# A change to a kernel

A Trainium2 kernel in Tile. Each change is traced through the code before it is run; then its result is given, and at the end why.

## The inputs

The reference program's inputs, by name, type and shape:

~~~text
x: float32 [16, 128, 256]
ctx_512: float32 [16, 128, 128]
itok_BxS2xS_0_7: int32 [16, 128, 128]
L0_attn_Wq: float32 [256, 256]
L0_attn_bq: float32 [256]
L0_attn_Wk: float32 [256, 256]
L0_attn_bk: float32 [256]
L0_attn_Wv: float32 [256, 256]
L0_attn_bv: float32 [256]
L0_attn_Wo: float32 [256, 256]
L0_attn_bo: float32 [256]
L0_xattn_proj_in: float32 [8, 512, 256]
L0_xattn_proj_out: float32 [8, 256, 512]
L0_ffn_weight: float32 [256, 256]
~~~

## The kernel

This version passes the check below.

~~~python
import math
from contextlib import ExitStack
import concourse.bass as bass
import concourse.tile as tile
from concourse import mybir
from concourse.bass import ts
from concourse.masks import make_identity
from concourse._compat import with_exitstack
F32 = mybir.dt.float32
BF16 = mybir.dt.bfloat16
I32 = mybir.dt.int32
AF = mybir.ActivationFunctionType
ALU = mybir.AluOpType
AX = mybir.AxisListType
P = 128
MASKED = -1e30
TAKEN = -3e38
MAGIC = 12582912.0
def view(ap, offset, dims):
    return bass.AP(ap.tensor, ap.offset + offset, [ap.ap[0], *dims])
@with_exitstack
def decoder_kernel(ctx: ExitStack, tc: tile.TileContext, i: dict, out: bass.AP):
    nc = tc.nc
    NB, S, D = 16, 128, 256
    NH, DH, TOPK = 16, 16, 32
    E, DFF = 8, 512
    SIZES = (1, 1, 2, 2, 2, 2, 2, 2, 2)
    FIRST = [sum(SIZES[:t]) for t in range(len(SIZES))]
    NT = len(SIZES)
    TB = max(SIZES)
    T = TB * S
    DC = D // P
    FIRST_UNITS = DC * SIZES[0]
    FC = DFF // P
    HC = NH // DC
    HG = HC // 2
    NQ = S // 32
    SCALE = 1.0 / (DH ** 0.5)
    const = ctx.enter_context(tc.tile_pool(name="const", bufs=1))
    wts = ctx.enter_context(tc.tile_pool(name="wts", bufs=1))
    b1 = ctx.enter_context(tc.tile_pool(name="b1", bufs=1))
    b2 = ctx.enter_context(tc.tile_pool(name="b2", bufs=2))
    b3 = ctx.enter_context(tc.tile_pool(name="b3", bufs=3))
    PS = bass.MemoryType.PSUM
    ps = ctx.enter_context(tc.tile_pool(name="ps", bufs=4, space=PS))
    psh = ctx.enter_context(tc.tile_pool(name="psh", bufs=2, space=PS))
    pso = ctx.enter_context(tc.tile_pool(name="pso", bufs=2, space=PS))
    ctx.enter_context(tc.manual_schedule(engines={e.engine for e in (nc.tensor, nc.vector, nc.scalar, nc.gpsimd)}))
    def psum(name, dtype=F32):
        return ps.tile([P, 512], dtype, tag="ps", name=name)
    def early(t, name, pool):
        if t > 3:
            return psum(name)
        if pool is psh:
            return pool.tile([P, 2, T], F32, tag="ph", name=name).rearrange("p w s -> p (w s)")
        return pool.tile([P, 512], F32, tag="po", name=name)
    def tokens(t):
        return slice(FIRST[t] * S, (FIRST[t] + SIZES[t]) * S)
    def load_T(t, q):
        xT = b3.tile([P, DC, T], F32, tag="xT", name=f"xT{t}")
        q.dma_start(xT[:, :, : SIZES[t] * S], i["xT"][:, tokens(t)].rearrange("(c p) s -> p c s", p=P))
        return xT
    def load_x(t):
        x = b3.tile([P, TB, D], F32, tag="x", name=f"x{t}")
        nc.sync.dma_start(x[:, : SIZES[t]], i["x"][tokens(t), :].rearrange("(b p) d -> p b d", p=P))
        return x
    def load(t, q):
        return load_T(t, q), load_x(t)
    def load_gates(t):
        n, bs = SIZES[t], slice(FIRST[t], FIRST[t] + SIZES[t])
        w = b3.tile([P, TB, S], F32, tag="ctx", name=f"ctx{t}")
        nc.sync.dma_start(w[:, :n], i["ctx_512"][bs].rearrange("b k s -> k b s"))
        k = b3.tile([P, TB, S], I32, tag="tok", name=f"tok{t}")
        nc.sync.dma_start(k[:, :n], i["itok"][bs].rearrange("b k s -> k b s"))
        return w, k
    def weight(name, loads):
        w = wts.tile([P, DC, D], F32, tag=name, name=name)
        src = i[name].rearrange("(c p) o -> p c o", p=P)
        for q, cols in loads:
            q.dma_start(w[:, :, cols], src[:, :, cols])
        return w
    wqT = weight("WqT", [(nc.scalar, ts(0, P))])
    xT0 = load_T(0, nc.sync)
    wkT = weight("WkT", [(nc.sync, ts(0, P))])
    bq = const.tile([P, DC], F32, name="bq")
    bk = const.tile([P, DC], F32, name="bk")
    nc.scalar.dma_start(bq, i["bq"])
    nc.scalar.dma_start(bk, i["bk"])
    nc.scalar.preload_act_table_set("natural_log_exp_and_others")
    loaded = xT0, load_x(0)
    for w, name in ((wqT, "WqT"), (wkT, "WkT")):
        nc.sync.dma_start(w[:, :, ts(1, P)], i[name].rearrange("(c p) o -> p c o", p=P)[:, :, ts(1, P)])
    wvT = weight("WvT", [(nc.sync, slice(0, D))])
    next_loaded = load(1, nc.sync)
    bo = const.tile([P, D], F32, name="bo")
    nc.sync.dma_start(bo, i["bo"].partition_broadcast(P))
    third_loaded = load(2, nc.sync)
    bv = const.tile([P, DC], F32, name="bv")
    with nc.allow_non_contiguous_dma(reason="one row"):
        nc.sync.dma_start(bv, i["bv"].rearrange("(c p) -> p c", p=P))
    woT = weight("WoT", [(nc.sync, slice(0, D))])
    wf = wts.tile([P, DC, D], F32, tag="Wf", name="Wf")
    nc.sync.dma_start(wf, i["Wf"].rearrange("(c p) o -> p c o", p=P))
    gates0 = load_gates(0)
    hada = wts.tile([P, P], F32, name="hada")
    w_in = wts.tile([P, E, DC, DFF], F32, name="w_in")
    w_out = wts.tile([P, E, FC, D], F32, name="w_out")
    def load_experts(es):
        for e in es:
            nc.sync.dma_start(w_in[:, e], i["w_in"][e].rearrange("(c p) d -> p c d", p=P))
            nc.sync.dma_start(w_out[:, e], i["w_out"][e].rearrange("(c p) d -> p c d", p=P))
    hm8 = const.tile([P, HC], F32, name="hm8")
    nc.gpsimd.memset(hm8, 1.0)
    for base, step in ((0, 1), (DH - 1, -1)):
        nc.gpsimd.affine_select(
            out=hm8, in_=hm8, compare_op=ALU.is_ge, fill=0.0, base=base, pattern=[[-DH * step, HC]],
            channel_multiplier=step,
        )
    hmask = const.tile([P, HG], F32, name="hmask")
    nc.gpsimd.tensor_tensor(hmask, hm8[:, :HG], hm8[:, HG:], ALU.add)
    cm4 = b2.tile([P, S], F32, tag="junk", name="cm4").rearrange("p (h k) -> p h k", h=HG)
    nc.gpsimd.memset(cm4, 0.0)
    nc.gpsimd.affine_select(
        out=cm4, in_=cm4, compare_op=ALU.is_ge, fill=MASKED, base=0, pattern=[[-32, HG], [-1, 32]], channel_multiplier=1
    )
    nc.gpsimd.affine_select(
        out=cm4, in_=cm4, compare_op=ALU.is_ge, fill=0.0, base=0, pattern=[[-32, HG], [0, 32]], channel_multiplier=1
    )
    cmask = const.tile([P, 32], F32, name="cmask")
    ident = const.tile([P, P], F32, name="ident")
    make_identity(nc, ident)
    ident16 = const.tile([P, P], BF16, name="ident16")
    nc.gpsimd.tensor_copy(ident16, ident)
    def buffers(shape, n, name):
        return [const.tile(shape, F32, name=f"{name}{k}") for k in range(n)]
    kTs = buffers([P, TB, 2, S], 5, "kT")
    pTs = buffers([P, HC, S], 2, "pT")
    vms = buffers([P, NH // 2, 3 * DH], 6, "vm")
    qblks = buffers([P, TB, NQ, HG, 32], 4, "qblk")
    def odd(vm):
        return vm[:, :, DH : 2 * DH]
    zero = const.tile([P, 1], F32, name="zero")
    nc.vector.memset(zero, 0.0)
    mask16 = [b1.tile([P, TB, D], BF16, tag=tag, name=f"mask_{tag}").rearrange("p b d -> p (b d)") for tag in ("qi", "qiT")]
    nc.vector.memset(mask16[0], 0.0)
    nc.vector.memset(mask16[1][:, :P], 0.0)
    for z in (kTs[0], kTs[1], qblks[0][:, 1], odd(vms[0])):
        nc.vector.memset(z, 0.0)
    nc.vector.tensor_reduce(cmask, cm4.rearrange("p h k -> p k h"), AX.X, ALU.add)
    for k, at, step, count, width in ((0, 320, 128, 2, 2), (0, 96, 128, 2, 1), (1, 32, 64, 2, 1)):
        nc.gpsimd.tensor_copy(
            view(mask16[k], at, [[step, count], [32, width], [1, 32]]),
            cmask.unsqueeze(1).unsqueeze(1).to_broadcast([P, count, width, 32]),
        )
    nc.vector.memset(pTs[0], 0.0)
    for kT in kTs[2:4]:
        nc.gpsimd.memset(kT, 0.0)
    for z in (odd(vms[1]), qblks[1], qblks[2], qblks[3], kTs[4]):
        nc.gpsimd.memset(z, 0.0)
    def zeros_later(zs):
        for z in zs:
            nc.scalar.copy(z, zero.unsqueeze(2).to_broadcast(list(z.shape)))
    ROW = 640
    PLACE = {(0, 3): 0, (1, 3): 128, (0, 2): 256, (0, 0): 352, (1, 2): 384, (1, 0): 480, (0, 1): 512, (1, 1): 576}
    BLOCKS = [(0, 0), (1, 0), (0, 1), (1, 1), (0, 2), (1, 2), (0, 3), (1, 3)]
    def keys(m):
        g, j = BLOCKS[m]
        return slice(PLACE[g, j], PLACE[g, j] + 32 * (j + 1))
    NEWTON = 0.5 ** (1 / 3)
    eps = const.tile([P, 1], F32, name="eps")
    nc.vector.memset(eps, 1e-5)
    log_n = const.tile([P, 1], F32, name="log_n")
    nc.vector.memset(log_n, math.log(NEWTON))
    def root_begin(mv, n, name, eng):
        var = b2.tile([P, TB], F32, tag="var", name=f"var_{name}")[:, :n]
        eng.tensor_scalar(var, mv[:, :n, 1], 1e-5, None, ALU.add)
        rstd = b2.tile([P, TB], F32, tag="rstd", name=f"rstd_{name}")[:, :n]
        nc.scalar.activation(rstd, mv[:, :n, 1], AF.Ln, bias=eps)
        nc.scalar.activation(rstd, rstd, AF.Exp, scale=-0.5, bias=log_n)
        return var, rstd
    def root_end(var, rstd, n, eng):
        for b in range(n):
            r = rstd[:, b : b + 1]
            eng.tensor_scalar(var[:, b : b + 1], var[:, b : b + 1], r, r, ALU.mult, ALU.mult)
            eng.tensor_scalar(r, var[:, b : b + 1], 1.5 / NEWTON, r, ALU.subtract, ALU.mult)
    def norm(dst, src, name, eng=nc.gpsimd):
        n = src.shape[1]
        mv = b2.tile([P, TB, 2], F32, tag="mv", name=f"mv_{name}")
        for b in range(n):
            st = b2.tile([P, 6], F32, tag="st", name=f"st_{name}_{b}")
            nc.vector.bn_stats(st, src[:, b])
            nc.vector.bn_aggr(mv[:, b], st)
        var, rstd = root_begin(mv, n, name, eng)
        yield
        if name[0] == "e":
            yield
        root_end(var, rstd, n, eng)
        if eng is nc.gpsimd:
            yield
        for b in range(n):
            nc.vector.tensor_scalar(
                dst[:, b], src[:, b], mv[:, b, 0:1], rstd[:, b : b + 1], ALU.subtract, ALU.mult
            )
    def queries_keys(t, c, xT):
        n = SIZES[t]
        pps = [early(t, f"pqk{t}_{c}", psh).rearrange("p (w s) -> p w s", w=2)] * 2
        if (t, c) == (0, 0):
            pps = [pps[0], psum("pk").rearrange("p (w s) -> p w s", w=2)]
        for j, w in enumerate((wqT, wkT)):
            for cc in range(DC):
                nc.tensor.matmul(
                    pps[j][:, j, : n * S], w[:, cc, ts(c, P)], xT[:, cc, : n * S], start=cc == 0, stop=cc == DC - 1
                )
        kT = kTs[(t * DC + c) % len(kTs)]
        qblk = qblks[t] if n == 1 else qblks[(t * DC + c + 2) % len(qblks)]
        if n == 1:
            qblk = qblk[:, c : c + 1]
        ins = None
        if (t, c) == (0, 0):
            for h in range(HG):
                nc.vector.tensor_scalar(
                    qblk[:, 0, :, h], pps[0][:, 0, :S].rearrange("p (m q) -> p m q", q=32),
                    bq[:, c : c + 1], hmask[:, h : h + 1], ALU.add, ALU.mult,
                )
        else:
            qT = b2.tile([P, TB, S], F32, tag="qT", name=f"qT{t}_{c}")
            ins = nc.scalar.activation(
                qT[:, :n], pps[0][:, 0, : n * S].rearrange("p (b s) -> p b s", b=n), AF.Identity, bias=bq[:, c : c + 1]
            )
        for g in range(2):
            rows = ts(g, 64)
            ins = nc.scalar.activation(
                kT[rows, :n, g], pps[1][rows, 1, : n * S].rearrange("p (b s) -> p b s", b=n), AF.Identity,
                bias=bk[rows, c : c + 1],
            )
        if (t, c) == (0, 1):
            for h in range(HG):
                src = qT[:, 0].rearrange("p (m q) -> p m q", q=32)
                if h % 2:
                    nc.scalar.activation(qblk[:, 0, :, h], src, AF.Copy, scale=hmask[:, h : h + 1])
                else:
                    ins = nc.gpsimd.tensor_scalar(qblk[:, 0, :, h], src, hmask[:, h : h + 1], None, ALU.mult)
        elif (t, c) != (0, 0):
            for h in range(HC):
                ins = nc.sync.dma_start(
                    qblk[ts(h, DH), :n, :, h % HG].rearrange("p b m q -> p (b m) q"),
                    qT[ts(h, DH), :n].rearrange("p b (m q) -> p (b m) q", q=32),
                )
        return qblk, kT, ins
    def values(t, xT, x):
        for b in range(SIZES[t]):
            pv = early(t, f"pv{t}_{b}", pso)
            for c in range(DC):
                nc.tensor.matmul(pv[:, :D], xT[:, c, ts(b, S)], wvT[:, c], start=c == 0, stop=c == DC - 1)
            ins = nc.scalar.copy(
                view(vms[(FIRST[t] + b) % len(vms)], 0, [[3 * DH, 8], [2 * DH, 2], [1, DH]]),
                pv[:, :D].rearrange("p (g h d) -> p g h d", g=8, h=2),
            )
    def residual(t):
        x = inputs[t][1]
        for b in range(SIZES[t]):
            nc.gpsimd.tensor_tensor(x[:, b], x[:, b], bo, ALU.add)
    def attn_scores(n, qblk, kT, b):
        parts = [psum(f"ps{k}_{n}") for k in range(2)]
        if n == 0:
            for k, cols in enumerate((slice(0, 512), slice(512, ROW))):
                part = parts[k][:, : cols.stop - cols.start]
                nc.tensor.matmul(part, ident16, mask16[k][:, : cols.stop - cols.start], start=True, stop=False)
        for j in (3, 2, 1, 0):
            at, step = PLACE[0, j] % 512, PLACE[1, j] - PLACE[0, j]
            ins = nc.tensor.matmul(
                view(parts[PLACE[0, j] // 512], at, [[step, 2], [1, 32 * (j + 1)]]),
                qblk[:, b, j].rearrange("p h q -> p (h q)"), kT[:, b, :, : 32 * (j + 1)], start=n > 0, stop=n > 0 or j < 2,
            )
        if n == 0:
            return lambda m: parts[keys(m).start // 512][:, keys(m).start % 512 :][:, : keys(m).stop - keys(m).start], ins
        sc = b2.tile([P, ROW], F32, tag="sc", name=f"sc{n}")
        for k, cols in enumerate((slice(0, 512), slice(512, ROW))):
            nc.scalar.copy(sc[:, cols], parts[k][:, : cols.stop - cols.start])
        for at, step, count, width in ((320, 128, 2, 2), (96, 128, 2, 1), (544, 64, 2, 1)):
            d = view(sc, at, [[step, count], [32, width], [1, 32]] if width > 1 else [[step, count], [1, 32]])
            m = cmask.unsqueeze(1).to_broadcast([P, count * width, 32])
            if width > 1:
                m = cmask.unsqueeze(1).unsqueeze(1).to_broadcast([P, count, width, 32])
            nc.gpsimd.tensor_tensor(d, d, m, ALU.add)
        return lambda m: sc[:, keys(m)], ins
    weights, mids = {}, {}
    def attn_weights(n, sc):
        wk = b3.tile([P, ROW], F32, tag="wk", name=f"wk{n}")
        ex = b2.tile([P, ROW], F32, tag="ex", name=f"ex{n}")
        weights[n] = wk
        nc.gpsimd.memset(wk[:, keys(1)], 0.0)
        m8 = b2.tile([P, len(BLOCKS), TOPK], F32, tag="m8", name=f"m8{n}")
        nb = b2.tile([P, len(BLOCKS)], F32, tag="nb", name=f"nb{n}")
        z = b2.tile([P, len(BLOCKS)], F32, tag="z", name=f"z{n}")
        d8 = b2.tile([P, len(BLOCKS) - 2, TOPK], F32, tag="d8", name=f"d8{n}")
        def exponentials(ms):
            for m in ms:
                nc.scalar.activation(
                    ex[:, keys(m)], sc(m), AF.Exp, bias=nb[:, m : m + 1], scale=SCALE,
                    accum_out=z[:, m : m + 1] if m < 2 else None,
                )
        late = n == FIRST_UNITS
        for r in range(TOPK // 8):
            left = (lambda m: wk[:, keys(m)]) if r else sc
            for m in range(0 if r == 0 else 2, len(BLOCKS)):
                nc.vector.max(m8[:, m, ts(r, 8)], left(m))
            if r == 0:
                nc.vector.tensor_scalar(nb, m8[:, :, 0], -SCALE, None, ALU.mult)
            if r == TOPK // 8 - 1:
                (nc.gpsimd if 3 < n <= LAST[2] else nc.vector).tensor_tensor(
                    d8, m8[:, 2:], m8[:, 2:, 0:1].to_broadcast([P, len(BLOCKS) - 2, TOPK]), ALU.subtract
                )
                nc.scalar.activation(d8, d8, AF.Exp, scale=SCALE)
            yield
            if r == 1 + late:
                exponentials(range(4))
            if r == 2:
                exponentials(range(4, len(BLOCKS)))
            for m in range(2, len(BLOCKS)):
                nc.vector.match_replace(wk[:, keys(m)], m8[:, m, ts(r, 8)], left(m), TAKEN)
            yield
        unfinished[n] = wk, ex, z, d8
        if n not in lag:
            attn_finish(n)
        yield
    unfinished = {}
    def attn_finish(n):
        wk, ex, z, d8 = unfinished.pop(n)
        nc.vector.tensor_reduce(z[:, 2:], d8, AX.X, ALU.add)
        rz = b2.tile([P, len(BLOCKS)], F32, tag="rz", name=f"rz{n}")
        nc.vector.reciprocal(rz, z)
        for cols in (slice(0, PLACE[0, 0]), slice(PLACE[1, 2], ROW)):
            nc.vector.scalar_tensor_tensor(wk[:, cols], wk[:, cols], TAKEN, ex[:, cols], ALU.is_equal, ALU.mult)
        for j, src in ((3, wk), (1, wk), (2, wk), (0, ex)):
            eng = nc.vector if n < FIRST_UNITS and j > 1 else nc.gpsimd
            at, step, size = PLACE[0, j], PLACE[1, j] - PLACE[0, j], 32 * (j + 1)
            eng.tensor_tensor(
                view(wk, at, [[step, 2], [1, size]]), view(src, at, [[step, 2], [1, size]]),
                rz[:, 2 * j : 2 * j + 2].unsqueeze(2).to_broadcast([P, 2, size]), ALU.mult,
            )
    def attn_turn(n):
        p = weights.pop(n)
        big = psum(f"pta{n}")
        mid = mids[n] = psum(f"ptb{n}")
        for k, at in enumerate((256, 384, 0, 128)):
            nc.tensor.transpose(big[:, ts(k, P)], p[:, at : at + P], ident)
        nc.tensor.transpose(mid[:, :P], p[:, 512 : 512 + P], ident)
        pT = pTs[n % len(pTs)]
        for rows, src, heads, q in (
            (96, big[0:96, 0:256], slice(0, 8), 64),
            (32, big[96:128, 0:256], slice(0, 8), 0),
            (128, big[:, 256:512], slice(0, 8), 96),
            (64, mid[0:64, :P], slice(0, 4), 32),
            (64, mid[64:128, :P], slice(4, 8), 32),
        ):
            nc.scalar.copy(pT[0:rows, heads, q : q + 32], src.rearrange("p (h q) -> p h q", q=32))
    def attn_apply(n, vm, oT, c, b):
        pT = pTs[n % len(pTs)]
        av = mids.pop(n)[:, P : P + S]
        for k in range(2):
            for g in range(4):
                h = 2 * g + k
                nc.tensor.matmul(
                    av[ts(g, 32)], vm[:, c * HC // 2 + g, k * DH : (k + 2) * DH], pT[:, h], start=k == 0, stop=k == 1
                )
        nc.scalar.activation(oT[:, c, ts(b, S)], av, AF.Identity, bias=bv[:, c : c + 1])
    def attn_end(t, oT, x):
        n = SIZES[t]
        r = b1.tile([P, TB, D], F32, tag="r", name=f"r1_{t}")
        py = psum(f"py{t}").rearrange("p (b d) -> p b d", b=TB)
        for b in range(n):
            for c in range(DC):
                nc.tensor.matmul(py[:, b], oT[:, c, ts(b, S)], woT[:, c], start=c == 0, stop=c == DC - 1)
        yield
        nc.vector.scalar_tensor_tensor(r[:, :n], py[:, :n], -1.0, x[:, :n], ALU.mult, ALU.subtract)
        x1 = b2.tile([P, TB, D], F32, tag="x1", name=f"x1_{t}")
        yield from norm(x1[:, :n], r[:, :n], f"a{t}", nc.vector)
        yield
        todo.append((t, x1, transposed(t, x1)))
    def transposed(t, x1):
        n = SIZES[t]
        x1T = b2.tile([P, DC, T], F32, tag="x1T", name=f"x1T{t}")
        pt = psum(f"px1{t}").rearrange("p (c s) -> p c s", c=DC)
        for b in range(n):
            for c in range(DC):
                nc.tensor.transpose(pt[:, c, ts(b, S)], x1[:, b, ts(c, P)], ident)
        nc.scalar.copy(x1T[:, :, : n * S], pt[:, :, : n * S])
        return x1T
    gates = {}
    gating, summed = {}, {}
    def token_gates(t):
        summed[t] = -1
        n, (w, tok) = SIZES[t], gate_inputs.pop(t)
        wt = b1.tile([P, 2, TB, S], F32, tag="wt", name=f"wt{t}")
        tf = wt[:, 1]
        nc.gpsimd.tensor_copy(tf[:, :n], tok[:, :n])
        yield
        pg = psum(f"pg{t}").rearrange("p (a b s) -> p a b s", a=2, b=TB)
        for b in range(n):
            nc.tensor.transpose(pg[:, 0, b], w[:, b], ident)
            nc.tensor.transpose(pg[:, 1, b], tf[:, b], ident)
        nc.scalar.copy(wt[:, :, :n], pg[:, :, :n])
        gates[t] = gate = b2.tile([P, TB, E], F32, tag="gate", name=f"gate{t}")
        yield
        for e in range(E):
            for b in range(n):
                junk = b2.tile([P, S], F32, tag="junk", name=f"junk{t}_{b}_{e}")
                nc.vector.scalar_tensor_tensor(
                    junk, wt[:, 1, b], float(e), wt[:, 0, b], ALU.is_equal, ALU.mult,
                    accum_out=gate[:, b, e : e + 1],
                )
            summed[t] = e
            yield
    def experts(t, x1, x1T, acc):
        n = SIZES[t]
        up_cost, down_cost = 0.2 + 0.8 * n, 1.8
        def down(e, hT, bs=range(n)):
            while summed[t] < e:
                next(gating[t])
            part = None
            if t < NT - 1:
                part = b2.tile([P, TB, D], F32, tag="part", name=f"part{t}_{e}")
            for b in bs:
                po = pso.tile([P, 512], F32, tag="po", name=f"po{t}_{e}_{b}")[:, :D]
                for f in range(FC):
                    nc.tensor.matmul(
                        po, hT[:, f, ts(b, S)], w_out[:, e, f], start=f == 0, stop=f == FC - 1
                    )
                if t == NT - 1:
                    nc.vector.scalar_tensor_tensor(
                        acc[:, b], po, gates[t][:, b, e : e + 1], (acc if e else x1)[:, b], ALU.mult, ALU.add
                    )
                else:
                    nc.scalar.activation(part[:, b], po, AF.Copy, scale=gates[t][:, b, e : e + 1])
                yield down_cost
            if t < NT - 1:
                sums.append(lambda: nc.gpsimd.tensor_tensor(
                    acc[:, :n], (acc if e else x1)[:, :n], part[:, :n], ALU.add
                ))
        waiting, sums, tiles = None, [], {}
        if t == NT - 1:
            hadas = b2.tile([P, ROW], F32, tag="sc", name="hadas")[:, : 2 * P].rearrange("p (k d) -> p k d", k=2)
            for k in range(2):
                nc.sync.dma_start(hadas[:, k], i["hada"][ts(k, P), ts(k, P)])
            nc.gpsimd.memset(hadas[:, 0, 0:1], 0.0)
        def last_steps(order):
            for k in order:
                next(ends[k], None)
        for e in range(E):
            hT = b2.tile([P, FC, T], F32, tag="hT", name=f"hT{t}_{e}")
            for k in range(FC // 2):
                ph = psh.tile([P, 2, T], F32, tag="ph", name=f"ph{t}_{e}_{k}")
                for f in range(2):
                    for c in range(DC):
                        nc.tensor.matmul(
                            ph[:, f, : n * S], w_in[:, e, c, ts(2 * k + f, P)], x1T[:, c, : n * S],
                            start=c == 0, stop=c == DC - 1,
                        )
                ins = nc.scalar.activation(hT[:, ts(k, 2), : n * S], ph[:, :, : n * S], AF.Relu)
                if k == 1 and sums:
                    sums.pop(0)()
                yield up_cost
            if t == NT - 1 and e == E - 1:
                ends = [last_ffn(t, b, acc, tiles, hadas) for b in range(n)]
                for b in range(n):
                    yield from down(*waiting, [b])
                    last_steps([0, 0, 0] * b)
                    yield from down(e, hT, [b])
                last_steps((0, 1, 1, 0, 1, 1, 1, 0, 0, 1, 0, 0, 0, 1, 1, 1, 1, 0, 1))
                return
            if waiting:
                yield from down(*waiting)
            waiting = (e, hT)
        yield from down(*waiting)
        for add in sums:
            add()
    def cost(n):
        return E * (2 * (0.2 + 0.8 * n) + 1.8 * n)
    wfT = wts.tile([P, DC, D], BF16, name="wfT")
    wfs = wts.tile([P, D], F32, name="wfs")
    def ternary():
        for c in range(DC):
            s = b2.tile([P, 1], F32, tag="ws", name=f"ws{c}")
            up = b1.tile([P, D], F32, tag="t1", name=f"wup{c}")
            nc.scalar.activation(up, wf[:, c], AF.Abs, accum_out=s)
            nc.gpsimd.tensor_scalar(s, s, 1.0 / D, 1e-5, ALU.mult, ALU.max)
            half = b2.tile([P, 2], F32, tag="wrs", name=f"wrs{c}")
            for k, f in enumerate((0.5, -0.5)):
                nc.gpsimd.tensor_scalar(half[:, k : k + 1], s, f, None, ALU.mult)
            nc.gpsimd.tensor_scalar(up, wf[:, c], half[:, 0:1], None, ALU.is_gt)
            lo = b1.tile([P, D], F32, tag="t2", name=f"wlo{c}")
            nc.gpsimd.tensor_scalar(lo, wf[:, c], half[:, 1:2], None, ALU.is_lt)
            tern = b2.tile([P, D], BF16, tag="tern", name=f"tern{c}")
            nc.gpsimd.tensor_tensor(tern, up, lo, ALU.subtract)
            yield
            yield
            pt = psum(f"pwf{c}", BF16)
            for k in range(DC):
                nc.tensor.transpose(pt[:, ts(k, P)], tern[:, ts(k, P)], ident16)
            nc.scalar.copy(wfT[:, :, ts(c, P)], pt[:, :D].rearrange("p (c s) -> p c s", c=DC))
            pw = psum(f"pws{c}")
            nc.tensor.matmul(pw[:, :P], s.to_broadcast([P, P]), ident, start=True, stop=True)
            nc.scalar.copy(wfs[:, ts(c, P)], pw[:, :P])
        yield
    FFN_STEPS = 19
    def tmp(name, tag, dtype=F32):
        return b1.tile([P, TB, D], dtype, tag=tag, name=name)
    def product(y, pf, s, x2, n, eng):
        for b in range(n):
            nc.vector.scalar_tensor_tensor(y[:, b], pf[:, b], s[:, b : b + 1], wfs, ALU.mult, ALU.mult)
        eng.tensor_tensor(x2, y, x2, ALU.add)
    def pairs(a, c, half):
        n = a.shape[1]
        return view(a, c * half, [[2 * half, n * D // (2 * half)], [1, half]])
    def ffn(t, acc):
        n, toks = (2, slice(0, 2 * S)) if t == 1 else (SIZES[t], tokens(t))
        x2 = tmp(f"x2_{t}", "x2")[:, :n]
        yield from norm(x2, acc[:, :n], f"e{t}", nc.vector if t < 3 else nc.gpsimd)
        yield
        xh = x2
        for k in range(8):
            from_, xh, half = xh, tmp(f"xh{t}_{k}", ("t1", "xh")[k % 2])[:, :n], P >> k
            for c, op in enumerate((ALU.add, ALU.subtract)):
                nc.gpsimd.tensor_tensor(pairs(xh, c, half), pairs(from_, 0, half), pairs(from_, 1, half), op)
            yield
        s = b2.tile([P, TB], F32, tag="qs", name=f"qs{t}")[:, :n]
        nc.vector.tensor_reduce(s, xh, AX.X, ALU.max, apply_absolute_value=True)
        nc.vector.tensor_scalar(s, s, 16 * 1e-5, 1.0 / 7.0, ALU.max, ALU.mult)
        rs = b2.tile([P, TB], F32, tag="qrs", name=f"qrs{t}")[:, :n]
        nc.vector.reciprocal(rs, s)
        nc.gpsimd.tensor_scalar(s, s, 1.0 / 16.0, None, ALU.mult)
        q = tmp(f"q{t}", "t1")[:, :n]
        for b in range(n):
            nc.vector.tensor_scalar(q[:, b], xh[:, b], rs[:, b : b + 1], MAGIC, ALU.mult, ALU.add)
        qi = tmp(f"qi{t}", "qi", BF16)[:, :n]
        nc.vector.tensor_scalar(qi, q, MAGIC, 7.0, ALU.subtract, ALU.min)
        yield
        pq = psum(f"pq{t}", BF16).rearrange("p (b d) -> p b d", b=TB)
        for b in range(n):
            for c in range(DC):
                nc.tensor.transpose(pq[:, b, ts(c, P)], qi[:, b, ts(c, P)], ident16)
        qT = tmp(f"qiT{t}", "qiT", BF16)[:, :n]
        nc.scalar.copy(qT, pq[:, :n])
        yield
        pf = psum(f"pf{t}").rearrange("p (b d) -> p b d", b=TB)
        for b in range(n):
            for c in range(DC):
                nc.tensor.matmul(pf[:, b], qT[:, b, ts(c, P)], wfT[:, c], start=c == 0, stop=c == DC - 1)
        yield
        y = tmp(f"y{t}", "t2")[:, :n]
        product(y, pf, s, x2, n, nc.gpsimd)
        yield
        yield from norm(y, x2, f"f{t}")
        nc.sync.dma_start(out[toks, :].rearrange("(b p) d -> p b d", p=P), y)
        yield
    def last_ffn(t, b, acc, tiles, hadas):
        tag = f"{t}_{b}"
        def part(name, tag, dtype=F32):
            if name not in tiles:
                tiles[name] = tmp(f"{name}{t}", tag, dtype)
            return tiles[name][:, b]
        hada_0, hada_n = hadas[:, 0], hadas[:, 1]
        def norm_begin(src, name):
            mv = b2.tile([P, TB, 2], F32, tag="mv", name=f"mv_{name}{tag}")
            st = b2.tile([P, 6], F32, tag="st", name=f"st_{name}{tag}")
            nc.vector.bn_stats(st, src)
            nc.vector.bn_aggr(mv[:, 0], st)
            return mv[:, 0], root_begin(mv, 1, f"{name}{tag}", nc.vector)
        pt = psum(f"psd{tag}")
        for c in range(DC):
            nc.tensor.transpose(pt[:, ts(c, P)], acc[:, b, ts(c, P)], ident)
        accT = part("accT", "xh")
        nc.scalar.copy(accT, pt[:, :D])
        yield
        mv, (var, w) = norm_begin(acc[:, b], "e")
        yield
        root_end(var, w, 1, nc.vector)
        least = b2.tile([P, 1], F32, tag="least", name=f"least{tag}")
        nc.gpsimd.tensor_scalar(least, mv[:, 1:2], 1e-5, w, ALU.add, ALU.mult)
        nc.gpsimd.tensor_scalar(least, least, -1e-5 / 7.0, None, ALU.mult)
        yield
        px = psum(f"pxh{tag}")
        for k in range(DC):
            for c in range(DC):
                nc.tensor.matmul(
                    px[:, ts(k, P)], accT[:, ts(c, P)], (hada_0, hada, hada_n)[k + k * c], start=c == 0, stop=c == DC - 1
                )
        yield
        s = b2.tile([P, TB], F32, tag="qs", name=f"qs{tag}")[:, :1]
        nc.vector.tensor_reduce(s, px[:, :D], AX.X, ALU.max, apply_absolute_value=True)
        nc.vector.tensor_scalar(s, s, 1.0 / 7.0, least, ALU.mult, ALU.max)
        rs = b2.tile([P, TB], F32, tag="qrs", name=f"qrs{tag}")[:, :1]
        nc.vector.reciprocal(rs, s)
        q = part("q", "t2")
        nc.vector.tensor_scalar(q, px[:, :D], rs, MAGIC, ALU.mult, ALU.add)
        qi = part("qi", "qi", BF16)
        nc.vector.tensor_scalar(qi, q, MAGIC, 7.0, ALU.subtract, ALU.min)
        x2 = part("x2", "x2")
        nc.gpsimd.tensor_scalar(x2, acc[:, b], mv[:, 0:1], w, ALU.subtract, ALU.mult)
        nc.gpsimd.tensor_tensor(s, s, w, ALU.mult)
        yield
        pq = psum(f"pq{tag}", BF16)
        for c in range(DC):
            nc.tensor.transpose(pq[:, ts(c, P)], qi[:, ts(c, P)], ident16)
        qT = part("qiT", "qiT", BF16)
        nc.scalar.copy(qT, pq[:, :D])
        yield
        pf = psum(f"pf{tag}")
        for c in range(DC):
            nc.tensor.matmul(pf[:, :D], qT[:, ts(c, P)], wfT[:, c], start=c == 0, stop=c == DC - 1)
        yield
        y = part("y", "r")
        nc.vector.scalar_tensor_tensor(y, pf[:, :D], s, wfs, ALU.mult, ALU.mult)
        yield
        nc.vector.tensor_tensor(x2, y, x2, ALU.add)
        yield
        mv, (var, w) = norm_begin(x2, "f")
        yield
        eng = nc.vector if b == SIZES[t] - 1 else nc.gpsimd
        root_end(var, w, 1, eng)
        eng.tensor_scalar(y, x2, mv[:, 0:1], w, ALU.subtract, ALU.mult)
        toks = slice((FIRST[t] + b) * S, (FIRST[t] + b + 1) * S)
        nc.sync.dma_start(out[toks, :], y)
        yield
    units = [(t, c, b) for t in range(NT) for c in range(DC) for b in range(SIZES[t])]
    inputs, qk, outs, scores = {0: loaded, 1: next_loaded, 2: third_loaded}, {}, {}, {}
    gate_inputs = {0: gates0}
    todo = []
    projected = []
    def project(u):
        if u >= len(units) or units[u][:2] in projected:
            return
        t, c, _ = units[u]
        projected.append((t, c))
        *qk[t, c], ins = queries_keys(t, c, inputs[t][0])
        if c == 0 and 2 < t < NT - 1:
            inputs[t + 1] = load(t + 1, nc.sync)
        if (t, c) in ((2, 0), (3, 0)):
            with tc.issue_after(ins.ins):
                load_experts(range(3) if t == 2 else range(3, E))
                if t == 3:
                    nc.sync.dma_start(hada, i["hada"][0:P, 0:P])
        if (t, c) == (1, DC - 1):
            gate_inputs[1] = load_gates(1)
    def carry(t):
        if t < NT:
            values(t, *inputs[t])
            residual(t)
    def score(u):
        if u < len(units):
            t, c, b = units[u]
            scores[u], ins = attn_scores(u, *qk[t, c], b)
            return ins
    STEPS = 2 * (TOPK // 8) + 1
    LAG = 1
    LAST = [DC * sum(SIZES[: t + 1]) - 1 for t in range(NT)]
    plan = {}
    lag = {u: LAG for u in range(len(units)) if u > FIRST_UNITS and u not in LAST}
    def at(step, fn, *args):
        plan.setdefault(step, []).append(lambda: fn(*args))
    def open_tile(t):
        outs[t] = b2.tile([P, DC, T], F32, tag="oT", name=f"oT{t}")
    def products(u):
        t, c, b = units[u]
        attn_apply(u, vms[(FIRST[t] + b) % len(vms)], outs[t], c, b)
    ending = {}
    def end(t):
        if t not in ending:
            ending[t] = attn_end(t, outs[t], inputs[t][1])
        next(ending[t], None)
    def next_of_gates(t):
        if t not in gating:
            gating[t] = token_gates(t)
        next(gating[t], None)
    def next_gates(t):
        if t < NT:
            gate_inputs[t] = load_gates(t)
    for u, (t, c, b) in enumerate(units):
        s, quick = STEPS * (u + 1), u < FIRST_UNITS
        if (c, b) == (0, 0):
            at(s - STEPS, open_tile, t)
        if u in lag:
            at(s + lag[u], attn_finish, u)
        late = lag.get(u, 0)
        turn = s + (0 if quick else late + 2 if u in lag else 1)
        at(turn, attn_turn, u)
        at(turn + 2, products, u)
        if u == LAST[t]:
            for k in (2, 3, 4, 4) if quick else (4, 6, 8, 9):
                at(s + k, end, t)
            for k in (-3, -1, *range(5, 5 + E)) if quick else (-5, -3, *range(9, 9 + E)):
                at(s + k, next_of_gates, t)
            at(s - 1, next_gates, t + 2)
    for u in range(len(units) - 1):
        at(STEPS * u + (5 if u == FIRST_UNITS else 1), score, u + 1)
    for step, u in ((3, 2), (5, 3), (7, 4), (STEPS + 3, 6), (2 * STEPS + 3, 8)):
        at(step, project, u)
    for step, t in ((3, 1), (7, 2), (2 * STEPS + 5, 3)):
        at(step, carry, t)
    for u in range(FIRST_UNITS + 1, len(units)):
        at(STEPS * u + 5, project, u + 6)
        if u + 6 < len(units) and units[u + 6][1:] == (0, 0):
            at(STEPS * u + 7, carry, units[u + 6][0])
    for step, zs in ((1, [odd(vms[2]), odd(vms[3])]), (6, [pTs[1], odd(vms[4]), odd(vms[5])])):
        at(step, zeros_later, zs)
    weights_of_last = ternary()
    for step in (38, 40, 47, 49, 56):
        at(step, next, weights_of_last)
    begin = [STEPS * (LAST[t] + 1) + (5, 14)[t] if t < 2 else STEPS * (LAST[t] + 1) + 10 for t in range(NT)]
    def attention():
        project(0)
        score(0)
        project(1)
        carry(0)
        inputs[3] = load(3, nc.sync)
        for u in range(len(units)):
            yield from attn_weights(u, scores.pop(u))
        for _ in range(begin[-1] - STEPS * len(units)):
            yield
    def rest():
        ready = None
        for t in range(NT):
            while not todo:
                yield None
            _, x1, x1T = todo.pop(0)
            if t != 1:
                both = b2.tile([P, TB, D], F32, tag="acc", name=f"acc{t}")
            acc = both[:, t : t + 1] if t < 2 else both
            slots, taken, first = E * (2 + SIZES[t]), 0, 5 if t < 4 else 3
            for k, c in enumerate(experts(t, x1, x1T, acc)):
                if ready and (k - first) * FFN_STEPS >= taken * (slots - 1 - first):
                    taken += 1
                    next(ready, None)
                yield c
            for _ in ready or ():
                pass
            ready = ffn(t, both) if 0 < t < NT - 1 else None
    def pace(step):
        got = 0.0
        for t in range(NT - 1):
            part = min(max(step - begin[t], 0), begin[t + 1] - begin[t])
            got += cost(SIZES[t]) * part / (begin[t + 1] - begin[t])
        return got
    work = rest()
    done = 0.0
    for step, _ in enumerate(attention()):
        for fn in plan.get(step, ()):
            fn()
        while done < pace(step):
            c = next(work)
            if c is None:
                break
            done += c
    for _ in work:
        pass
def kernel(**inputs):
    import numpy as np
    import concourse.bacc as bacc
    from concourse.bass_utils import run_bass_kernel_spmd
    a = {k: np.asarray(v) for k, v in inputs.items()}
    D, P_ = 256, 128
    x = a["x"].reshape(-1, D)
    h = np.array([[1.0]])
    while h.shape[0] < D:
        h = np.block([[h, h], [h, -h]])
    laid = {
        "x": x,
        "xT": x.T,
        "ctx_512": a["ctx_512"],
        "itok": a["itok_BxS2xS_0_7"],
        "WqT": a["L0_attn_Wq"].T,
        "WkT": a["L0_attn_Wk"].T,
        "WvT": a["L0_attn_Wv"].T,
        "WoT": a["L0_attn_Wo"].T,
        "bq": a["L0_attn_bq"].reshape(2, P_).T,
        "bk": a["L0_attn_bk"].reshape(2, P_).T,
        "bv": a["L0_attn_bv"],
        "bo": a["L0_attn_bo"],
        "w_in": a["L0_xattn_proj_in"].transpose(0, 2, 1),
        "w_out": a["L0_xattn_proj_out"].transpose(0, 2, 1),
        "Wf": a["L0_ffn_weight"],
        "hada": (h / np.sqrt(D)).astype(np.float32),
    }
    nc = bacc.Bacc("TRN2", target_bir_lowering=False, num_devices=1)
    arrays, args = {}, {}
    for name, v in laid.items():
        v = np.ascontiguousarray(v)
        arrays[f"in_{name}"] = v
        args[name] = nc.dram_tensor(f"in_{name}", v.shape, mybir.dt.from_np(v.dtype), kind="ExternalInput").ap()
    out = nc.dram_tensor("out_y", x.shape, F32, kind="ExternalOutput").ap()
    with tile.TileContext(nc) as tc:
        decoder_kernel(tc, args, out)
    r = run_bass_kernel_spmd(nc, [arrays], core_ids=[0])
    return r.results[0]["out_y"].reshape(a["x"].shape)
~~~

## The check

Each version is built for the chip and then run in the instruction-level simulator with its race detector on. The run must end, and the outputs must be finite and agree with the reference within bounds. A version can fail by a data race, a semaphore race, a deadlock, NaN or inf, wrong values, a read of memory that it has not written, or a refusal by the build. The simulator fills memory that was never written with NaN and refuses most reads of bytes that still belong to an earlier tile. Tile gives a tile its slot at its first write; tiles of one tag take their slots in the order in which the code first writes them, while other ready work may be reordered; a deadlock over slots is found when the kernel is built. The race detector takes semaphore waits and drains, with what follows from them, as order. Queue order serves between TensorE's matmuls and transposes, except in the row-tile case below; on another engine it does not order a compute instruction's write after an earlier compute instruction's read, whatever the distance. It also counts as data races, when nothing orders them, two engines on one PSUM bank and 32-partition quadrant, reads included; two matmuls from different row tiles of one tiling mode into one bank and quadrant; and two Pool instructions in which different Q7 cores both read or both write the same 16 partitions, the cores being counted from each operand's start partition. A wait on an engine's compute instruction covers its earlier compute instructions. Most reads of SBUF or PSUM bytes last written under another tensor's name are refused, padding included.

## Change 1, to the kernel above

~~~diff
--- before.py
+++ after.py
@@ -24,7 +24,7 @@
     NB, S, D = 16, 128, 256
     NH, DH, TOPK = 16, 16, 32
     E, DFF = 8, 512
-    SIZES = (1, 1, 2, 2, 2, 2, 2, 2, 2)
+    SIZES = (1, 1, 2, 2, 2, 2, 2, 2, 1, 1)
     FIRST = [sum(SIZES[:t]) for t in range(len(SIZES))]
     NT = len(SIZES)
     TB = max(SIZES)
@@ -212,8 +212,8 @@
                     pps[j][:, j, : n * S], w[:, cc, ts(c, P)], xT[:, cc, : n * S], start=cc == 0, stop=cc == DC - 1
                 )
         kT = kTs[(t * DC + c) % len(kTs)]
-        qblk = qblks[t] if n == 1 else qblks[(t * DC + c + 2) % len(qblks)]
-        if n == 1:
+        qblk = qblks[t] if t < 2 else qblks[(t * DC + c + 2) % len(qblks)]
+        if t < 2:
             qblk = qblk[:, c : c + 1]
         ins = None
         if (t, c) == (0, 0):
@@ -467,7 +467,7 @@
                     yield from down(*waiting, [b])
                     last_steps([0, 0, 0] * b)
                     yield from down(e, hT, [b])
-                last_steps((0, 1, 1, 0, 1, 1, 1, 0, 0, 1, 0, 0, 0, 1, 1, 1, 1, 0, 1))
+                last_steps((0, 1, 1, 0, 1, 1, 1, 0, 0, 1, 0, 0, 0, 1, 1, 1, 1, 0, 1) if n == 2 else [0] * 11)
                 return
             if waiting:
                 yield from down(*waiting)
@@ -698,10 +698,12 @@
         at(step, project, u)
     for step, t in ((3, 1), (7, 2), (2 * STEPS + 5, 3)):
         at(step, carry, t)
-    for u in range(FIRST_UNITS + 1, len(units)):
-        at(STEPS * u + 5, project, u + 6)
-        if u + 6 < len(units) and units[u + 6][1:] == (0, 0):
-            at(STEPS * u + 7, carry, units[u + 6][0])
+    chunks = [u for u, (_, _, b) in enumerate(units) if b == 0]
+    for u, v in zip(chunks, chunks[3:]):
+        if u > FIRST_UNITS:
+            at(STEPS * u + 5, project, v)
+            if units[v][1] == 0:
+                at(STEPS * u + 7, carry, units[v][0])
     for step, zs in ((1, [odd(vms[2]), odd(vms[3])]), (6, [pTs[1], odd(vms[4]), odd(vms[5])])):
         at(step, zeros_later, zs)
     weights_of_last = ternary()
~~~

### Trace

1. The diff, hunk by hunk.
 - `SIZES` goes from nine tiles to ten: (1,1,2,2,2,2,2,2,1,1). It moves `FIRST`, `NT`, `LAST`, `begin` and plan steps near the end.
 - The `qblk` choice is keyed on `t < 2` in place of `n == 1`. It touches `qblks[0..3]`.
 - `last_steps` gets `[0] * 11` for a one-block last tile.
 - The loop of `project`/`carry` runs over `chunks` paired three apart. It touches `projected`, `vms`, `kTs`, tags `xT` and `x`, and PSUM pools.

2. Numbers. The sum is 1+1+12+2 = 16 = NB. `FIRST` is 0,1,2,4,6,8,10,12,14,15. `len(units)` is 32. Units 0-3 belong to tiles 0 and 1, then four each for tiles 2-7 (4-27), then 28,29 for tile 8 and 30,31 for tile 9. `STEPS` = 9, `FIRST_UNITS` = 2. `LAST` = 1,3,7,11,15,19,23,27,29,31.

3. `qblk` for tiles 8 and 9. Index (16+2)%4 = 2, then 3, 0, 1. The full `[P, TB, ...]` buffers are used, with `:n` = 1 block written and `b` = 0 read. Without the edit, `qblks[8]` would be out of range; `t < 2` keeps tiles 0 and 1 as before. This hunk closes.

4. `last_steps([0] * 11)`. `last_ffn` yields after accT, norm_begin, root_end, px, s/q, qT, pf, y, x2 add, norm_begin and the output DMA, which is 11. With n = 1, `[0,0,0]*0` is empty and `down` runs for block 0. The eleventh `next` issues the DMA. In the old tuple each of 0 and 1 also gets its eleven (block 1 has 11; block 0 has 8 plus 3). The count agrees.

5. `chunks` = 0,1,2,3,4,6,8,...,26,28,29,30,31. The pairs with u > 2 begin with (3,8), (4,10), (6,12) and end with (22,28), (24,29), (26,30), (28,31). Is any work lost or doubled? For (3,8), `project(8)` returns early because step 21 did it. However `units[8][1] == 0`, so `carry(3)` is planned at step 34, while `(2 * STEPS + 5, 3)` already plans it at step 23. The old loop began at u = 3 with unit 9 = (3,0,1), which failed `== (0, 0)`. So `residual(3)` runs twice: `x[:, b] + bo` leaves x + 2·bo, and `attn_end` reads it only from step 112. `values(3)` repeats the same result into `vms[4]`, `vms[5]`, and `xT3` is still live, since `xT6` takes its slot later. This is a value fault for batches 4 and 5 if `bo` is nonzero.

6. Loads at the end. `project(28)` at step 203 loads tile 9. `x9` takes the slot of `x6`, whose last reads in `attn_end` come at step 222. The load is on sync, which is not among the manually scheduled engines, so it may move later; `residual(9)` on Pool is at step 241, after those reads. `vms[2]` and `vms[3]` (batches 14, 15) last served batches 8 and 9, done long before step 205. These close.

7. Gates with short tiles. For t = 7, s = 9·28 = 252: `next_of_gates` runs at 247, 249 and 261..268. For t = 8, s = 9·30 = 270: it runs at 265, 267 and 279..286. Tag `wt` is in `b1`, one slot. At step 265 the t = 7 call (e = 4) is followed by the first call of `token_gates(8)`: `nc.gpsimd.tensor_copy(tf[:, :n], tok[:, :n])`, the first write of wt8. The reads of wt7 for e = 5, 6, 7 are Vector instructions issued at steps 266, 267, 268. Before the change, neighbouring tiles were 36 steps apart, so the copy came at s+31, after s+16; now it is at s+13.

8. Could `down` have pulled wt7's reads ahead? `while summed[t] < e` only forces e up to the current down. `begin[7]` = 262 and `begin[8]` = 280, so pace is 57.6/18 = 3.2 per step with each yield costing 1.8. At step 265 only k = 4, 5 are reached, down of e = 0. It pulls nothing.

9. Does that inversion alone hang? The Pool copy waits until wt7 is released, which needs the Vector e = 7 read at step 268. Vector can reach it unless some Vector instruction before it needs Pool work queued behind the copy. The manual schedule covers Vector and Pool, so the issue order stands, and both queues are strict FIFO by the Trainium skill's TensorE page (ACT/DVE strict FIFO, GPSIMD per-Q7 strict FIFO).

10. Attention instructions of unit 29 in steps 266-268: `match_replace`, `max` and the `d8` subtract, on Vector since n > `LAST[2]`. Their `wk` memset on Pool came at step 261. No dependence there.

11. The FFN of tile 6 interleaves with `experts(7)`: `first` = 3, `slots` = 32, so the rule is (k−3)·19 ≥ taken·28. Advances come at k = 3, 5 (38≥28), 6 (57≥56), 8 (95≥84). Costs place k = 2,3 in step 264, k = 4,5 in step 265, k = 6,7 in step 266 (12.6, 14.4 against 12.8), k = 8 in step 267 (14.4 < 16.0). Todo for tile 7 is filled at step 261, so no stall shifts this.
 - Advance 1 (step 264): stats and `root_begin`, with `var` on Pool, before the copy.
 - Advance 2 (step 265): the empty `yield` for names starting with "e".
 - Advance 3 (step 266): `root_end(var, rstd, n, eng)` with `eng` = Pool, since t = 6 ≥ 3. It is queued behind the wt8 copy.
 - Advance 4 (step 267): `nc.vector.tensor_scalar(dst[:, b], ..., rstd[:, b : b + 1], ...)`, which reads that rstd on Vector.
 The e = 7 gate read follows at step 268, behind advance 4 on Vector.

12. The cycle: Pool copy into wt8 → release of wt7 → Vector gate read e = 7 → Vector normalisation for `x2_6` (queued ahead of it) → Pool `root_end` → Pool copy into wt8 (queued ahead of it). Does an alternative slot break it? `b1` has `bufs=1`, and tf is a part of the same `wt` tile. None does. Tile 9 repeats the slot inversion (283 against reads to 286).

13. Ranking. The slot cycle lies in fixed instruction orders and is found when the kernel is built, before any value exists. The doubled `bo` of step 5 would show only if the kernel ran. Reordering within Vector or Pool is excluded by the manual schedule, which is what the forecast leans on. The expected outcome is a deadlock over the `wt` slot at build.

Verdict before the run: it deadlocks (chance of passing: 3 in 100).

### Result

The version deadlocked.

~~~text
DeadlockException: Deadlock detected!
Tile wt8_6416 (needed by I-6417, InstTensorCopy from kernel.py::397) is waiting for a slot of tag 'wt' of pool 'b1' (bufs=1); all of that tag's slots are held by wt7_5924.
If the tiles on a line above must be live at the same time, raise bufs= for their tag or give some of them another tag.
  line 794, in kernel: with tile.TileContext(nc) as tc:
~~~

## Trying a fix

Steps 7 and 12 found it: `wt8_6416` is the `tensor_copy` at step 265, `wt7_5924` holds the only `wt` slot until step 268. One repair is to begin tiles 8 and 9's gates after those reads. Step 5's doubled `carry(3)` is mended too.

~~~diff
--- before.py
+++ after.py
@@ -690,5 +690,5 @@
             for k in (2, 3, 4, 4) if quick else (4, 6, 8, 9):
                 at(s + k, end, t)
-            for k in (-3, -1, *range(5, 5 + E)) if quick else (-5, -3, *range(9, 9 + E)):
+            for k in (-3, -1, *range(5, 5 + E)) if quick else (*((-5, -3) if t < NT - 2 else (-1, 1)), *range(9, 9 + E)):
                 at(s + k, next_of_gates, t)
             at(s - 1, next_gates, t + 2)
@@ -701,5 +701,5 @@
     chunks = [u for u, (_, _, b) in enumerate(units) if b == 0]
     for u, v in zip(chunks, chunks[3:]):
-        if u > FIRST_UNITS:
+        if u > FIRST_UNITS + 1:
             at(STEPS * u + 5, project, v)
             if units[v][1] == 0:
~~~

`wt8` is now first written at step 269, after `wt7`'s last read at 268, and `wt9` at 287, after 286, so the slot waits follow code order. Dropping the pair (3, 8) leaves `project(8)` at step 21 and one `carry(3)` at 23. The transposes into `pg` move to steps 271 and 289, beside `attn_turn`; `big` is released earlier in code, so at most `mid`, `pf` and `pg` share the four slots. A later hidden fault at the tail remains possible. Chance of passing: 87 in 100.

The patched version passed the check.

The run confirms that starting the gates of tiles 8 and 9 later ends the deadlock; the patched version was not run on a chip. For the check it cures the fault, since each `wt` copy now follows the previous tile's planned reads in code order. It gives up the earlier start of those two gate preparations. The guard `FIRST_UNITS + 1` against the second `carry(3)` was not tested alone; that it drops the pair (3, 8) is read from the code. In the try, `wt8_6416` is the tile that the copy writes, not the copy itself. The try's count of PSUM tiles leaves out `score(31)`, also planned for step 271: after `pg` it takes two more `ps` tiles while `mid` is still held.

## Why change 1 failed

The first write of the next tile in a one-slot tag waits for the old tile's last read. Where each engine keeps its issue order, a write that stands before that read in the code deadlocks if the read, or work ahead of it on its queue, needs work queued behind the write. The slot rule is in the message; the kept order on Pool and Vector follows from `manual_schedule` in the code. Before the change, tiles from 2 on ended 36 steps apart, so the copy at s + 31 came after the last planned read at s + 16.

On a chip. The build stops while the instructions are being ordered, so no program exists and nothing reaches a chip.

The trace in hindsight. The forecast was right. Steps 7 to 12 decided it. The message does not print the path through `root_end`; the passing run shows only that the hang goes once the copies come after the reads.

Step 5 is two steps early in "`attn_end` reads it only from step 112": the call at 112 issues the matmuls and yields, and `x` is read at the second call, 108 + 6 = 114.

Step 7 is too wide in "neighbouring tiles were 36 steps apart": tiles 0 and 1 end 18 steps apart, at 18 and 36. There the copy into wt1 comes at 36 - 5 = 31, one step after the last planned read of wt0 at 18 + 12 = 30, so it does not change the verdict.

The second fault of step 5, `carry(3)` at both 23 and 34 adding `bo` twice, was never reached by a run: the failing version stopped in the build, and the patched version skips the pair (3, 8).

To carry over. When a change shortens tiles in a step-planned schedule, recompute for each tag the step of a tile's first write against the last read of the tile whose slot it takes. Where the write now comes first, follow what those reads' engine waits for on the writer's queue.
